# A change to a kernel

A Trainium2 kernel in Tile for eight cores. Each change is traced through the code before it is run; then its result is given, and at the end why.

## The inputs

From the reference program:

~~~python
kernel_name = 'mk_adaln_d1_jaxref_r8_f686fd'
~~~

The reference program's inputs, by name, type and shape, before any split over the cores:

~~~text
L0_attn_x: bfloat16 [8, 256, 128]
L0_attn_norm_w: bfloat16 [128]
L0_attn_in_proj_w: bfloat16 [772, 128]
L0_attn_conv_w: bfloat16 [256, 4]
L0_attn_conv_b: bfloat16 [256]
L0_attn_A_log: bfloat16 [4]
L0_attn_D: bfloat16 [4]
L0_attn_dt_bias: bfloat16 [4]
L0_attn_out_proj_w: bfloat16 [128, 256]
L0_ffn_norm_gamma: bfloat16 [128]
L0_ffn_slot_norm_gamma: bfloat16 [128]
L0_ffn_slot_embeds: bfloat16 [8, 64, 128]
L0_ffn_w1: bfloat16 [8, 128, 512]
L0_ffn_b1: bfloat16 [8, 512]
L0_ffn_w2: bfloat16 [8, 512, 128]
L0_ffn_b2: bfloat16 [8, 128]
L0_c: bfloat16 [8, 128]
L0_wmod: bfloat16 [128, 768]
~~~

## The kernel

This version passes the check below.

~~~python
import math
import concourse.bass as bass
from concourse import mybir
from concourse.libnrt import ArmIdentity, PhysicalAddress
from concourse.replica_groups import get_dma_mask_from_physical
F32 = mybir.dt.float32
BF = mybir.dt.bfloat16
ACT = mybir.ActivationFunctionType
ALU = mybir.AluOpType
CORES = ("core_a", "core_b", "hbm")
def input_shard_spec():
    return {"L0_attn_x": (CORES, None, None), "L0_c": (CORES, None)}
def bc(ap, axis, n):
    ap = ap.unsqueeze(axis)
    shape = list(ap.shape)
    shape[axis] = n
    return ap.to_broadcast(shape)
def kernel(tc, ins, outs):
    nc = tc.nc
    x_d = ins["L0_attn_x"]
    out = outs[0]
    V, S, T, G, SY = nc.vector, nc.scalar, nc.tensor, nc.gpsimd, nc.sync
    from contextlib import ExitStack
    with ExitStack() as ctx:
        ctx.enter_context(nc.allow_low_precision(reason="bf16 matmul operands"))
        sb = ctx.enter_context(tc.sbuf_pool(name="sbuf", bufs=1))
        ps = ctx.enter_context(tc.psum_pool(name="psum", bufs=1))
        def tile(shape, dt, name):
            return sb.tile(shape, dt, name=name)
        def bank(b, name, dt=F32):
            return ps.tile([128, 512 if dt == F32 else 1024], dt, name=name, tag="b%d" % b)
        ctx.enter_context(tc.manual_schedule())
        wip = ins["L0_attn_in_proj_w"]
        ccol = tile([128, 1], BF, "ccol")
        xt = tile([128, 2, 128], BF, "xt")
        cw = tile([128, 2, 4], BF, "cw")
        wix = tile([128, 2, 128], BF, "wix")
        wmod = tile([128, 768], BF, "wmod")
        wib = tile([128, 2, 128], BF, "wib")
        wiz = tile([128, 2, 128], BF, "wiz")
        wdt = tile([4, 128], BF, "wdt")
        dtb = tile([1, 4], BF, "dtb")
        cb = tile([1, 256], BF, "cb")
        alog = tile([128, 4], BF, "alog")
        dsk = tile([128, 4], BF, "dsk")
        wo = tile([128, 256], BF, "wo")
        se = tile([128, 4, 128], BF, "se")
        w1 = tile([128, 8, 512], BF, "w1")
        w2 = tile([128, 8, 4, 128], BF, "w2")
        b1 = tile([8, 512], BF, "b1")
        b2 = tile([8, 128], BF, "b2")
        def row(ap):
            return ap.rearrange("(o d) -> o d", o=1)
        def col(name, key):
            t = tile([128, 1], BF, name)
            SY.dma_start(out=t[:], in_=ins[key].rearrange("(d o) -> d o", o=1))
            return t
        SY.dma_start(out=xt[:], in_=x_d[0].rearrange("(p j) d -> p j d", j=2))
        S.dma_start(out=ccol[:], in_=ins["L0_c"].rearrange("o d -> d o"))
        S.preload_act_table_set("natural_log_exp_and_others")
        SY.dma_start(out=wmod[:], in_=ins["L0_wmod"][:, :])
        SY.dma_start(out=cw[:], in_=ins["L0_attn_conv_w"].rearrange("(p c) k -> p c k", c=2))
        SY.dma_start(out=wix[:], in_=wip[256:512, :].rearrange("(p c) d -> p c d", c=2))
        nw = col("nw", "L0_attn_norm_w")
        SY.dma_start(out=wdt[:], in_=wip[768:772, :])
        SY.dma_start(out=wib[:], in_=wip[512:768, :].rearrange("(c p) d -> p c d", c=2))
        SY.dma_start(out=wiz[:], in_=wip[0:256, :].rearrange("(p c) d -> p c d", c=2))
        SY.dma_start(out=dtb[:], in_=row(ins["L0_attn_dt_bias"]))
        SY.dma_start(out=cb[:], in_=row(ins["L0_attn_conv_b"]))
        SY.dma_start(out=alog[:], in_=row(ins["L0_attn_A_log"]).to_broadcast([128, 4]))
        SY.dma_start(out=dsk[:], in_=row(ins["L0_attn_D"]).to_broadcast([128, 4]))
        SY.dma_start(out=wo[:], in_=ins["L0_attn_out_proj_w"][:, :])
        SY.dma_start(out=se[:], in_=ins["L0_ffn_slot_embeds"].rearrange("(c e) s d -> (e s) c d", e=2))
        gam = col("gam", "L0_ffn_norm_gamma")
        sgam = col("sgam", "L0_ffn_slot_norm_gamma")
        for h in range(2):
            SY.dma_start(out=w1[:, 4 * h : 4 * h + 4, :], in_=ins["L0_ffn_w1"][4 * h : 4 * h + 4].rearrange("e d h -> d e h"))
        SY.dma_start(out=b1[:], in_=ins["L0_ffn_b1"][:, :])
        SY.dma_start(out=b2[:], in_=ins["L0_ffn_b2"][:, :])
        for h in range(2):
            SY.dma_start(out=w2[:, 4 * h : 4 * h + 4], in_=ins["L0_ffn_w2"][4 * h : 4 * h + 4].rearrange("e (p c) d -> p e c d", c=4))
        zer = tile([128, 512], BF, "zer")
        ones = tile([128, 128], BF, "ones")
        V.memset(zer[:], 0.0)
        V.memset(ones[:], 1.0)
        wscr = [bank(7, "wscr")]
        def warm(n, w=512):
            for _ in range(n):
                T.matmul(wscr[-1][:, 0:w], lhsT=zer[:, 0:128], rhs=zer[:, 0:w], start=True, stop=True)
        warm(6)
        warm(1, 256)
        hnT = tile([128, 259], BF, "hnT")
        V.memset(hnT[:, 0:3], 0.0)
        onesm = tile([128, 128], BF, "onesm")
        V.memset(onesm[:], 1.0 / 128.0)
        eps5 = tile([128, 1], F32, "eps5")
        V.memset(eps5[:], 1e-5)
        eps6 = tile([128, 1], F32, "eps6")
        V.memset(eps6[:], 1e-6)
        big = 2.0**30
        rbig = 2.0**15
        CAP = 1e12 * math.sqrt(128.0)
        l2b = tile([128, 1], F32, "l2b")
        V.memset(l2b[:], 0.5 * math.log(big) + 0.5 * math.log(128.0))
        ident = tile([128, 128], BF, "ident")
        U = tile([128, 128], BF, "U")
        nU = tile([128, 128], BF, "nU")
        mpos = tile([128, 128], BF, "mpos")
        SU = tile([128, 128], BF, "SU")
        hot = tile([8, 8, 64], BF, "hot")
        G.affine_select(out=ident[:], in_=ones[:], compare_op=ALU.is_equal, fill=0.0, base=0, pattern=[[-1, 128]], channel_multiplier=1)
        G.affine_select(out=mpos[:], in_=zer[:, 0:128], compare_op=ALU.is_ge, fill=1e30, base=0, pattern=[[1, 128]], channel_multiplier=-1)
        G.affine_select(out=U[:], in_=ones[:], compare_op=ALU.is_ge, fill=0.0, base=0, pattern=[[1, 128]], channel_multiplier=-1)
        G.affine_select(out=SU[:], in_=ones[:], compare_op=ALU.is_ge, fill=0.0, base=-1, pattern=[[-1, 128]], channel_multiplier=1)
        G.tensor_scalar_mul(nU[:], U[:], -1.0)
        st1 = tile([128, 2, 6], F32, "st1")
        mv1 = tile([128, 2, 2], F32, "mv1")
        rs1 = tile([128, 2], F32, "rs1")
        xh1 = tile([128, 2, 128], BF, "xh1")
        ec = tile([128, 1], F32, "ec")
        sc = tile([128, 1], BF, "sc")
        nwf = tile([128, 1], F32, "nwf")
        dgc = tile([128, 2, 4, 128], BF, "dgc")
        mod = tile([128, 6], F32, "mod")
        c1 = tile([128, 2], F32, "c1")
        modv = mod[:].rearrange("p (b k) -> p b k", b=2)
        hT = tile([128, 2, 128], BF, "hT")
        sqT = tile([128, 2, 128], BF, "sqT")
        lnr = tile([128, 2, 128], F32, "lnr")
        rb = tile([128, 2, 128], BF, "rb")
        WxT = tile([128, 4, 128, 2], BF, "WxT")
        WdT = tile([128, 4], BF, "WdT")
        WbT = tile([128, 2, 128], BF, "WbT")
        WzT = tile([128, 128, 2], BF, "WzT")
        gv = modv[:, :, 2]
        ga_abs = tile([128, 2], F32, "ga_abs")
        sg = tile([128, 2], F32, "sg")
        gate = tile([128, 2], F32, "gate")
        dga = tile([128, 128], BF, "dga")
        dgah = tile([128, 128], BF, "dgah")
        dgg = tile([128, 2, 128], BF, "dgg")
        dgsb = tile([128, 128], BF, "dgsb")
        dgD = tile([128, 4, 128], BF, "dgD")
        pm = bank(0, "pm")
        pT1 = [bank(1, "pT10", BF), bank(2, "pT11", BF)]
        pwx = [bank(3, "pwx0"), bank(4, "pwx1")]
        pwb = bank(5, "pwb")
        pwd = bank(6, "pwd")
        for j in range(2):
            V.bn_stats(st1[:, j, :], xt[:, j, :])
        for j in range(2):
            V.bn_aggr(mv1[:, j, :], st1[:, j, :])
        S.activation(ec[:], ccol[:], ACT.Exp, scale=-1.0)
        V.tensor_scalar_add(ec[:], ec[:], 1.0)
        V.reciprocal(ec[:], ec[:])
        V.tensor_mul(sc[:], ec[:], ccol[:])
        cwf = tile([128, 2, 4], F32, "cwf")
        V.tensor_copy(cwf[:], cw[:])
        S.activation(rs1[:], mv1[:, :, 1], ACT.Ln, bias=eps5[:])
        S.activation(rs1[:], rs1[:], ACT.Exp, scale=-0.5)
        for c, k in ((1, 3), (0, 0), (0, 1), (0, 2), (0, 3)):
            G.tensor_scalar(dgc[:, c, k, :], ident[:], cwf[:, c, k : k + 1], 1.0, op0=ALU.mult, op1=ALU.mult)
        for k in range(3):
            S.activation(dgc[:, 1, k, :], ident[:], ACT.Copy, scale=cwf[:, 1, k : k + 1])
        for j in range(6):
            T.matmul(pm[:, j : j + 1], lhsT=wmod[:, 128 * j : 128 * j + 128], rhs=sc[:], start=True, stop=True)
        warm(1, 256)
        for j in range(2):
            V.tensor_scalar(xh1[:, j, :], xt[:, j, :], mv1[:, j, 0:1], rs1[:, j : j + 1], op0=ALU.subtract, op1=ALU.mult)
            T.transpose(pT1[j][:, 0:128], xh1[:, j, :], ident[:])
            warm(1, 256 + 128 * j)
            if j == 0:
                V.tensor_scalar_add(c1[:], pm[:, 0:6].rearrange("p (b k) -> p b k", b=2)[:, :, 1], 1.0)
                V.tensor_copy(mod[:], pm[:, 0:6])
        for j in range(2):
            V.tensor_scalar(hT[:, j, :], pT1[j][:, 0:128], c1[:, 0:1], mod[:, 0:1], op0=ALU.mult, op1=ALU.add)
            S.activation(sqT[:, j, :], hT[:, j, :], ACT.Square)
        V.tensor_copy(nwf[:], nw[:])
        T.matmul(pwd[:, 0:4], lhsT=wdt[:], rhs=ident[0:4, 0:4], start=True, stop=True)
        pms = [bank(0, "pms0"), bank(1, "pms1")]
        T.matmul(pms[0][:, 0:128], lhsT=onesm[:], rhs=sqT[:, 0, :], start=True, stop=True)
        T.matmul(pwx[1][:], lhsT=wix[:, 1, :], rhs=dgc[:, 1], start=True, stop=True)
        for i in range(2):
            T.matmul(pwb[:, 128 * i : 128 * i + 128], lhsT=wib[:, i, :], rhs=ident[:], start=True, stop=True)
        T.matmul(pms[1][:, 0:128], lhsT=onesm[:], rhs=sqT[:, 1, :], start=True, stop=True)
        T.matmul(pwx[0][:], lhsT=wix[:, 0, :], rhs=dgc[:, 0], start=True, stop=True)
        for j in range(2):
            S.activation(lnr[:, j, :], pms[j][:, 0:128], ACT.Ln, bias=eps6[:])
        for j in range(2):
            S.activation(rb[:, j, :], lnr[:, j, :], ACT.Exp, scale=-0.5)
        pwz = bank(2, "pwz")
        for i in range(2):
            T.matmul(pwz[:, 128 * i : 128 * i + 128], lhsT=wiz[:, i, :], rhs=ident[:], start=True, stop=True)
        V.scalar_tensor_tensor(ga_abs[:], in0=gv, scalar=-1.0, in1=gv, op0=ALU.mult, op1=ALU.max)
        V.tensor_scalar(sg[:], gv, 0.0, None, op0=ALU.is_ge)
        V.tensor_scalar_mul(WxT[:, :, :, 1], pwx[1][:].rearrange("d (k p) -> d k p", k=4), nwf[:])
        V.tensor_scalar_mul(WdT[:], pwd[:, 0:4], nwf[:])
        hnv = hnT[:, 3:259].rearrange("d (p j) -> d j p", j=2)
        for j in range(2):
            V.tensor_mul(hnv[:, j, :], hT[:, j, :], rb[:, j, :])
        V.tensor_scalar_mul(WbT[:].rearrange("d c p -> d (c p)"), pwb[:, 0:256], nwf[:])
        eA = tile([128, 4], F32, "eA")
        S.activation(eA[:], alog[:], ACT.Exp)
        S.activation(WxT[:, :, :, 0], pwx[0][:].rearrange("d (k p) -> d k p", k=4), ACT.Copy, scale=nwf[:])
        G.tensor_scalar(sg[:], sg[:], 2.0, -1.0, op0=ALU.mult, op1=ALU.add)
        G.tensor_scalar_max(ga_abs[:], ga_abs[:], 0.25)
        G.tensor_mul(gate[:], ga_abs[:], sg[:])
        G.tensor_scalar(dgah[:], ident[:], gate[:, 0:1], 0.5, op0=ALU.mult, op1=ALU.mult)
        for h in range(4):
            G.tensor_scalar(dgD[:, h, :], ident[:], dsk[:, h : h + 1], 0.5, op0=ALU.mult, op1=ALU.mult)
        for dst, src in ((dga[:], gate[:, 0:1]), (dgg[:, 0, :], gate[:, 1:2]), (dgg[:, 1, :], mod[:, 4:5]), (dgsb[:], mod[:, 3:4])):
            G.tensor_scalar(dst, ident[:], src, 1.0, op0=ALU.mult, op1=ALU.mult)
        ones1 = ones[0:1, :]
        segs = [bank(0, "seg0"), bank(1, "seg1")]
        sgx = bank(5, "segx")
        for i in range(2):
            T.matmul(segs[i][:], lhsT=ident[:], rhs=bc(mpos[:], 1, 4), start=True, stop=False, skip_group_check=True)
        pxc = bank(4, "pxc")
        pdtb = bank(6, "pdt")
        for i in range(2):
            T.matmul(pdtb[:, 4 * i : 4 * i + 4], lhsT=ones1, rhs=dtb[:], start=i == 0, stop=False, skip_group_check=True)
        for i in range(2):
            T.matmul(pxc[:, 256 * i : 256 * i + 256], lhsT=ones1, rhs=cb[:], start=i == 0, stop=False, skip_group_check=True)
        for i in range(2):
            T.matmul(pdtb[:, 4 * i : 4 * i + 4], lhsT=hnT[:, 3 + 128 * i : 131 + 128 * i], rhs=WdT[:], start=False, stop=True, skip_group_check=True)
        pdt = pdtb[:, 0:8]
        pbc = [bank(3, "pbc0"), bank(7, "pbc1")]
        wscr.append(None)
        for i in range(2):
            T.matmul(pbc[i][:, 0:256], lhsT=WbT[:, i, :], rhs=hnT[:, 3:259], start=True, stop=True)
        dtm = tile([128, 8], F32, "dtm")
        dte = tile([128, 8], F32, "dte")
        dt = tile([128, 2, 4], F32, "dt")
        dtf = dt[:].rearrange("p i h -> p (i h)")
        abf = tile([128, 2, 4], BF, "abf")
        dth = tile([128, 2, 4], F32, "dth")
        edt = tile([128, 4], F32, "edt")
        BC = tile([128, 512], BF, "BC")
        thx = tile([128, 2, 256], BF, "thx")
        u = tile([128, 2, 4, 64], BF, "u")
        xdt = tile([128, 2, 4, 64], BF, "xdt")
        xde = tile([128, 4, 64], BF, "xde")
        e0 = tile([128, 4], F32, "e0")
        Gt = tile([128, 384], BF, "Gt")
        L = [tile([128, 4, 128], BF, "L%d" % q) for q in range(3)]
        M = [tile([128, 4, 128], BF, "M%d" % q) for q in range(3)]
        thz = tile([128, 512], F32, "thz")
        sz = tile([128, 512], F32, "sz")
        V.tensor_scalar_min(dtm[:], pdt, 30.0)
        S.activation(dte[:], dtm[:], ACT.Exp)
        S.activation(dte[:], dte[:], ACT.Ln, bias=1.0)
        S.preload_act_table_set("exp_and_others")
        V.tensor_max(dtf, dte[:], pdt)
        V.tensor_mul(abf[:], dt[:], bc(eA[:], 1, 2))
        V.tensor_scalar_mul(dth[:], dt[:], 0.5)
        V.tensor_copy(BC[:, 0:256], pbc[0][:, 0:256])
        V.tensor_copy(BC[:, 256:512], pbc[1][:, 0:256])
        V.tensor_scalar_mul(WzT[:].rearrange("d p c -> d c p"), pwz[:, 0:256].rearrange("d (c p) -> d c p", c=2), nwf[:])
        def xproj(i):
            o = pxc[:, 256 * i : 256 * i + 256]
            for k in range(4):
                T.matmul(o, lhsT=hnT[:, 128 * i + k : 128 * i + k + 128], rhs=WxT[:, k].rearrange("d p c -> d (p c)"), start=False, stop=k == 3, skip_group_check=True)
        def seg(sgm, i):
            for h in range(4):
                T.matmul(sgm[:, 128 * h : 128 * h + 128], lhsT=abf[:, i, h : h + 1].to_broadcast([128, 128]), rhs=U[:], start=sgm is sgx and h == 0, stop=sgm is sgx and h == 3, skip_group_check=True)
            if sgm is not sgx:
                T.matmul(sgm[:], lhsT=nU[:], rhs=bc(abf[:, i, :], 2, 128), start=False, stop=True, skip_group_check=True)
        xproj(0)
        xproj(1)
        pe0 = bank(6, "pe0")[:, 0:4]
        T.matmul(pe0, lhsT=SU[:], rhs=abf[:, 0, :], start=True, stop=True)
        seg(segs[0], 0)
        pg = bank(3, "pg")
        T.matmul(pg[:, 0:256], lhsT=BC[:, 0:128], rhs=BC[:, 256:512], start=True, stop=True)
        T.matmul(pg[:, 256:384], lhsT=BC[:, 128:256], rhs=BC[:, 384:512], start=True, stop=True)
        seg(sgx, 1)
        pz = bank(2, "pz")
        WzF = WzT[:].rearrange("d p c -> d (p c)")
        for c in range(2):
            T.matmul(pz[:, 256 * c : 256 * c + 256], lhsT=WzF[:, 128 * c : 128 * c + 128], rhs=hnT[:, 3:259], start=True, stop=True)
        seg(segs[1], 1)
        pwo = bank(7, "pwo")
        for c in range(2):
            T.matmul(pwo[:, 128 * c : 128 * c + 128], lhsT=wo[:, 128 * c : 128 * c + 128], rhs=dgah[:], start=True, stop=True)
        pcg = bank(6, "pcg")
        T.matmul(pcg[:, 0:256], lhsT=ones[:], rhs=dgg[:].rearrange("p k d -> p (k d)"), start=True, stop=False, skip_group_check=True)
        T.matmul(pcg[:, 128:256], lhsT=ones[:], rhs=ident[:], start=False, stop=True, skip_group_check=True)
        S.activation(thx[:, 0, :], pxc[:, 0:256], ACT.Tanh, scale=0.5)
        S.activation(thx[:, 1, :], pxc[:, 256:512], ACT.Tanh, scale=0.5)
        S.activation(e0[:], pe0, ACT.Exp, scale=-1.0)
        S.activation(L[0][:].rearrange("p h t -> p (h t)"), segs[0][:], ACT.Exp, scale=-1.0)
        S.activation(L[1][:].rearrange("p h t -> p (h t)"), sgx[:], ACT.Exp, scale=-1.0)
        S.activation(L[2][:].rearrange("p h t -> p (h t)"), segs[1][:], ACT.Exp, scale=-1.0)
        S.activation(thz[:], pz[:], ACT.Tanh, scale=0.5)
        V.tensor_copy(Gt[:, 0:128], pg[:, 0:128])
        for i in range(2):
            V.scalar_tensor_tensor(u[:, i].rearrange("p h q -> p (h q)"), in0=thx[:, i, :], scalar=1.0, in1=pxc[:, 256 * i : 256 * i + 256], op0=ALU.add, op1=ALU.mult)
        V.tensor_mul(edt[:], e0[:], dth[:, 0, :])
        V.tensor_copy(Gt[:, 128:384], pg[:, 128:384])
        G.tensor_mul(xdt[:, 0], u[:, 0], bc(dth[:, 0, :], 2, 64))
        G.tensor_mul(xde[:], u[:, 0], bc(edt[:], 2, 64))
        G.tensor_mul(xdt[:, 1], u[:, 1], bc(dth[:, 1, :], 2, 64))
        V.tensor_mul(M[0][:], L[0][:], bc(Gt[:, 0:128], 1, 4))
        V.tensor_mul(M[1][:], L[1][:], bc(Gt[:, 128:256], 1, 4))
        for c in range(2):
            V.tensor_mul(M[2][:, 2 * c : 2 * c + 2], L[2][:, 2 * c : 2 * c + 2], bc(Gt[:, 256:384], 1, 2))
        V.scalar_tensor_tensor(sz[:], in0=thz[:], scalar=1.0, in1=pz[:], op0=ALU.add, op1=ALU.mult)
        G.affine_select(out=hot[:], in_=bc(ones[0:8, 0:64], 1, 8), compare_op=ALU.is_equal, fill=0.0, base=0, pattern=[[-1, 8], [0, 64]], channel_multiplier=1)
        gs = tile([128, 2], F32, "gs")
        G.tensor_scalar_mul(gs[:, 0:1], gam[:], rbig)
        G.tensor_mul(gs[:, 1:2], gs[:, 0:1], sgam[:])
        py = [bank(4, "py0"), bank(3, "py1")]
        def ymm(q, h, first=False, last=False):
            p0 = 64 * (h % 2)
            lo = 0 if q in (0, 2) else 128
            lhs = {0: u[:, 0, h, :], 1: u[:, 1, h, :], 2: xdt[:, 0, h, :], 3: xde[:, h, :], 4: xdt[:, 1, h, :]}[q]
            rhs = dgD[:, h, :] if q < 2 else M[q - 2][:, h, :]
            T.matmul(py[h // 2][p0 : p0 + 64, lo : lo + 128], lhsT=lhs, rhs=rhs, start=first, stop=last, skip_group_check=True)
        for q in range(4):
            for h in range(4):
                ymm(q, h, first=q == 0)
        for h in range(4):
            ymm(4, h, last=True)
        WoT = tile([128, 2, 128], BF, "WoT")
        S.copy(WoT[:].rearrange("p c d -> p (c d)"), pwo[:, 0:256])
        cgb = tile([128, 2, 128], F32, "cgb")
        S.copy(cgb[:].rearrange("p k d -> p (k d)"), pcg[:, 0:256])
        S.preload_act_table_set("natural_log_exp_and_others")
        yg = tile([128, 2, 256], BF, "yg")
        for c in range(2):
            V.tensor_mul(yg[:, c, :], py[c][:, 0:256], sz[:, 256 * c : 256 * c + 256])
        ssq = tile([128, 4], F32, "ssq")
        junk = tile([128, 128], F32, "junk")
        for c in range(4):
            S.activation(junk[:], se[:, c, :], ACT.Square, accum_out=ssq[:, c : c + 1])
        wscr.append(bank(7, "wscr2"))
        po = [bank(2, "po0"), bank(6, "po1")]
        ygv = yg[:].rearrange("p c (t j) -> p c j t", j=2)
        for j in range(2):
            T.matmul(po[j][:, 0:128], lhsT=ident[:], rhs=xt[:, j, :], start=True, stop=False)
            T.matmul(po[j][:, 0:128], lhsT=hT[:, j, :], rhs=dga[:], start=False, stop=False)
        for c in range(2):
            for j in range(2):
                T.matmul(po[j][:, 0:128], lhsT=ygv[:, c, j, :], rhs=WoT[:, c, :], start=False, stop=c == 1)
        phT = [bank(0, "phT0"), bank(1, "phT1")]
        for j in range(2):
            T.matmul(phT[j][:, 0:128], lhsT=dgsb[:], rhs=ones[:], start=True, stop=False)
        warm(7)
        st2 = tile([128, 2, 6], F32, "st2")
        mv2 = tile([128, 2, 2], F32, "mv2")
        rs2 = tile([128, 2], F32, "rs2")
        xcc = tile([128, 2, 128], BF, "xcc")
        dgr2 = tile([128, 2, 128], BF, "dgr2")
        sn = tile([128, 4, 128], BF, "sn")
        snT = tile([128, 4, 128], BF, "snT")
        sq2 = tile([128, 2, 128], BF, "sq2")
        r2 = tile([128, 2, 128], F32, "r2")
        xnT = tile([128, 256], BF, "xnT")
        x1 = tile([128, 2, 128], F32, "x1")
        S.activation(ssq[:], ssq[:], ACT.Ln, scale=big)
        S.activation(ssq[:], ssq[:], ACT.Exp, scale=-0.5, bias=l2b[:])
        for j in range(2):
            V.bn_stats(st2[:, j, :], po[j][:, 0:128])
        for j in range(2):
            V.bn_aggr(mv2[:, j, :], st2[:, j, :])
        S.activation(rs2[:], mv2[:, :, 1], ACT.Ln, bias=eps5[:])
        S.activation(rs2[:], rs2[:], ACT.Exp, scale=-0.5)
        for j in range(2):
            V.scalar_tensor_tensor(xcc[:, j, :], in0=po[j][:, 0:128], scalar=mv2[:, j, 0:1], in1=cgb[:, 1, :], op0=ALU.subtract, op1=ALU.mult)
        G.tensor_scalar_min(ssq[:], ssq[:], CAP)
        for c in (2, 3):
            G.tensor_scalar(sn[:, c, :], se[:, c, :], ssq[:, c : c + 1], 1.0, op0=ALU.mult, op1=ALU.mult)
        pss = [bank(3, "pss0"), bank(4, "pss1")]
        psn = bank(5, "psn", BF)
        for j in range(2):
            V.tensor_scalar_mul(dgr2[:, j, :], ident[:], rs2[:, j : j + 1])
            T.matmul(phT[j][:, 0:128], lhsT=xcc[:, j, :], rhs=dgr2[:, j, :], start=False, stop=True)
            S.activation(sq2[:, j, :], phT[j][:, 0:128], ACT.Square)
        warm(2, 256)
        for c in (0, 1):
            V.tensor_scalar_mul(sn[:, c, :], se[:, c, :], ssq[:, c : c + 1])
        for j in range(2):
            T.matmul(pss[j][:, 0:128], lhsT=onesm[:], rhs=sq2[:, j, :], start=True, stop=True)
        for c in range(4):
            T.transpose(psn[:, 128 * c : 128 * c + 128], sn[:, c, :], ident[:])
        warm(3)
        for j in range(2):
            S.copy(x1[:, j, :], po[j][:, 0:128])
        for j in range(2):
            S.activation(r2[:, j, :], pss[j][:, 0:128], ACT.Ln, scale=big)
        for j in range(2):
            S.activation(r2[:, j, :], r2[:, j, :], ACT.Exp, scale=-0.5)
        V.tensor_scalar_mul(snT[:].rearrange("d c p -> d (c p)"), psn[:, 0:512], gs[:, 1:2])
        for j in range(2):
            V.scalar_tensor_tensor(xnT[:, 128 * j : 128 * j + 128], in0=r2[:, j, :], scalar=CAP / rbig, in1=phT[j][:, 0:128], op0=ALU.min, op1=ALU.mult)
        snF = snT[:].rearrange("d c p -> d (c p)")
        plt = [bank(2 + c, "plt%d" % c) for c in range(4)]
        pl = [bank(6, "pl0"), bank(7, "pl1")]
        def logits_T(c):
            for j in range(2):
                T.matmul(plt[c][:, 128 * j : 128 * j + 128], lhsT=snT[:, c, :], rhs=xnT[:, 128 * j : 128 * j + 128], start=j == 0, stop=j == 1, skip_group_check=True)
        def logits(c):
            for j in range(2):
                T.matmul(pl[c][:, 128 * j : 128 * j + 128], lhsT=xnT[:, 128 * j : 128 * j + 128], rhs=snT[:, c, :], start=j == 0, stop=False, skip_group_check=True)
        logits_T(0)
        logits_T(1)
        pxn = bank(1, "pxn", BF)
        for j in range(2):
            T.transpose(pxn[:, 128 * j : 128 * j + 128], xnT[:, 128 * j : 128 * j + 128], ident[:])
        logits_T(2)
        logits_T(3)
        logits(0)
        logits(1)
        xn = tile([128, 2, 129], BF, "xn")
        V.memset(xn[:, :, 128:129], 1.0)
        S.copy(xn[:, :, 0:128], pxn[:, 0:256].rearrange("p (j d) -> p j d", j=2))
        cmx = tile([128, 4], F32, "cmx")
        dgm = tile([128, 4, 128], BF, "dgm")
        rmx = tile([128, 2], F32, "rmx")
        rrs = tile([128, 2], F32, "rrs")
        E = tile([128, 4, 2, 128], BF, "E")
        P2n = tile([128, 2, 512], BF, "P2n")
        P2 = tile([128, 4, 256], BF, "P2")
        for c in range(4):
            V.tensor_reduce(cmx[:, c : c + 1], plt[c][:, 0:256], axis=mybir.AxisListType.X, op=ALU.max, negate=True)
            G.tensor_scalar(dgm[:, c, :], ident[:], cmx[:, c : c + 1], 1.0, op0=ALU.mult, op1=ALU.mult)
        pl += [bank(2, "pl2"), bank(3, "pl3")]
        plr = [bank(0, "plr0"), bank(1, "plr1")]
        def logits_r(j):
            T.matmul(plr[j][:], lhsT=xnT[:, 128 * j : 128 * j + 128], rhs=snF, start=True, stop=True)
        def dispatch(c):
            T.matmul(pl[c][:, 0:256], lhsT=ones[:], rhs=bc(dgm[:, c, :], 1, 2), start=False, stop=True, skip_group_check=True)
            S.activation(E[:, c].rearrange("p j e -> p (j e)"), pl[c][:, 0:256], ACT.Exp)
        def combine_w(j):
            V.tensor_reduce(rmx[:, j : j + 1], plr[j][:], axis=mybir.AxisListType.X, op=ALU.max, negate=True)
            S.activation(P2n[:, j, :], plr[j][:], ACT.Exp, bias=rmx[:, j : j + 1])
        logits_r(0)
        dispatch(0)
        logits(2)
        dispatch(1)
        logits_r(1)
        dispatch(2)
        combine_w(0)
        logits(3)
        dispatch(3)
        combine_w(1)
        S.preload_act_table(ACT.Gelu)
        hotF = hot[:].rearrange("e g s -> e (g s)")
        w1v = w1[:].rearrange("d e (p c) -> d e c p", c=4)
        b1v = b1[:].rearrange("e (p c) -> e c p", c=4)
        psl = [bank(5, "psl0"), bank(4, "psl1")]
        pst = [bank(2, "pst0", BF), None]
        ph = {(0, 0): bank(6, "ph00"), (0, 1): bank(7, "ph01"), (1, 0): bank(0, "ph10"), (1, 1): bank(1, "ph11")}
        rcs = tile([128, 2, 2], F32, "rcs")
        slN = tile([128, 2, 2, 128], BF, "slN")
        slT = tile([128, 2, 256], BF, "slT")
        H = tile([128, 2, 4, 256], BF, "H")
        def slots(q):
            for cc in range(2):
                for j in range(2):
                    T.matmul(psl[q][:, 129 * cc : 129 * cc + 129], lhsT=E[:, 2 * q + cc, j, :], rhs=xn[:, j, :], start=cc == 0 and j == 0, stop=cc == 1 and j == 1, skip_group_check=True)
            ps3 = psl[q][:, 0:258].rearrange("p (c d) -> p c d", c=2)
            V.reciprocal(rcs[:, q, :], ps3[:, :, 128])
            V.tensor_mul(slN[:, q], ps3[:, :, 0:128], bc(rcs[:, q, :], 2, 128))
        def slots_T(q):
            for cc in range(2):
                T.transpose(pst[q][:, 128 * cc : 128 * cc + 128], slN[:, q, cc, :], ident[:])
            V.tensor_scalar_mul(slT[:, q, :], pst[q][:, 0:256], gs[:, 0:1])
        def bias1(q):
            for cp in range(2):
                for cc in range(2):
                    T.matmul(ph[q, cp][:, 256 * cc : 256 * cc + 256], lhsT=b1v[:, 2 * cp + cc, :], rhs=hotF[:, 256 * q : 256 * q + 256], start=cc == 0, stop=False, skip_group_check=True)
        def expert1(q):
            for cp in range(2):
                for cc in range(2):
                    for e in range(4):
                        T.matmul(ph[q, cp][:, 256 * cc + 64 * e : 256 * cc + 64 * e + 64], lhsT=w1v[:, 4 * q + e, 2 * cp + cc, :], rhs=slT[:, q, 64 * e : 64 * e + 64], start=False, stop=cc == 1 and e == 3, skip_group_check=True)
                S.activation(H[:, q, 2 * cp : 2 * cp + 2, :].rearrange("p c s -> p (c s)"), ph[q, cp][:], ACT.Gelu)
        def rowsum(j):
            V.tensor_reduce(rrs[:, j : j + 1], P2n[:, j, :], axis=mybir.AxisListType.X, op=ALU.add)
        slots(0)
        bias1(0)
        rowsum(0)
        slots_T(0)
        slots(1)
        wscr.append(bank(3, "wscr3"))
        warm(1, 256)
        expert1(0)
        rowsum(1)
        pst[1] = bank(2, "pst1", BF)
        slots_T(1)
        bias1(1)
        expert1(1)
        V.reciprocal(rrs[:], rrs[:])
        for j in range(2):
            V.tensor_scalar_mul(P2n[:, j, :], P2n[:, j, :], rrs[:, j : j + 1])
        pP = bank(3, "pP", BF)
        for j in range(2):
            for c in range(4):
                T.transpose(pP[:, 256 * c + 128 * j : 256 * c + 128 * j + 128], P2n[:, j, 128 * c : 128 * c + 128], ident[:])
        V.tensor_copy(P2[:].rearrange("p c n -> p (c n)"), pP[:])
        peo = [bank(5, "peo0"), bank(4, "peo1")]
        for c in range(4):
            T.matmul(peo[c // 2][:, 128 * (c % 2) : 128 * (c % 2) + 128], lhsT=hot[:, 2 * c : 2 * c + 2, :], rhs=b2[:], start=c % 2 == 0, stop=False, skip_group_check=True)
        eo = tile([128, 4, 128], BF, "eo")
        pf = bank(2, "pf")
        def expert2(q):
            for c in range(4):
                for e in range(4):
                    p0, pr = 64 * (e % 2), e // 2
                    T.matmul(peo[q][p0 : p0 + 64, 128 * pr : 128 * pr + 128], lhsT=H[:, q, c, 64 * e : 64 * e + 64], rhs=w2[:, 4 * q + e, c, :], start=False, stop=c == 3 and e >= 2, skip_group_check=True)
            V.tensor_mul(eo[:, 2 * q : 2 * q + 2], peo[q][:, 0:256].rearrange("p (c d) -> p c d", c=2), bc(cgb[:, 0, :], 1, 2))
        def combine(q):
            for j in range(2):
                for c in (2 * q, 2 * q + 1):
                    T.matmul(pf[:, 128 * j : 128 * j + 128], lhsT=P2[:, c, 128 * j : 128 * j + 128], rhs=eo[:, c, :], start=j == 0 and c == 0, stop=c == 3, skip_group_check=True)
        expert2(0)
        expert2(1)
        combine(0)
        combine(1)
        res = tile([128, 2, 128], BF, "res")
        V.tensor_add(res[:].rearrange("p j d -> p (j d)"), pf[:, 0:256], x1[:].rearrange("p j d -> p (j d)"))
        phys = {}
        for k in range(512):
            a = ArmIdentity(k, n=512)
            phys[a.node_id_4, a.logical] = a.pa.phys
        def route(arm, r):
            base = arm.logical - arm.logical % 8
            return phys[arm.node_id_4, base + r], phys[arm.node_id_4, base]
        every = tile([128, 7, 256], BF, "every")
        halves = [slice(0, 64), slice(64, 128)]
        resf = res[:].rearrange("p j d -> p (j d)")
        with tc.collective(replica_groups=[list(range(8))], shared_outs=[every[:]], sems=2) as cc:
            for arm in tc.SwitchCoreId([mybir.EngineType.Pool, mybir.EngineType.SP]):
                r = arm.logical % 8
                if r == 0:
                    cc.wait_entry_barrier(synchronizes=[])
                    total = 0
                    for k in range(1, 8):
                        total += bin(get_dma_mask_from_physical(*route(arm, k))).count("1")
                    SY.dma_start(out=out[0].rearrange("(p j) d -> p (j d)", j=2), in_=resf)
                    for h, half in enumerate(halves):
                        cc.wait_inc(cc.sems[h], total, acquire=[every[half]])
                        SY.dma_start(out=out[1:8].rearrange("b (p j) d -> p b (j d)", j=2)[half], in_=every[half])
                else:
                    me, dst = route(arm, r)
                    pa = PhysicalAddress.from_phys(dst)
                    for h, half in enumerate(halves):
                        cc.remote_dma(every[half, r - 1, :], resf[half], remote_sem=cc.sems[h], pid=pa.pnc, routing_id=pa.rid, dma_engine_mask=get_dma_mask_from_physical(me, dst))
~~~

## The check

Each version is built for the chip and then run in the instruction-level simulator with its race detector on. The run must end, and the outputs must be finite and agree with the reference within bounds. A version can fail by a data race, a semaphore race, a deadlock, NaN or inf, wrong values, a read of memory that it has not written, or a refusal by the build. The simulator fills memory that was never written with NaN and refuses most reads of bytes that still belong to an earlier tile. Tile gives a tile its slot at its first write; tiles of one tag take their slots in the order in which the code first writes them, while other ready work may be reordered; a deadlock over slots is found when the kernel is built. The race detector takes semaphore waits and drains, with what follows from them, as order. Queue order serves between TensorE's matmuls and transposes, except in the row-tile case below; on another engine it does not order a compute instruction's write after an earlier compute instruction's read, whatever the distance. It also counts as data races, when nothing orders them, two engines on one PSUM bank and 32-partition quadrant, reads included; two matmuls from different row tiles of one tiling mode into one bank and quadrant; and two Pool instructions in which different Q7 cores both read or both write the same 16 partitions, the cores being counted from each operand's start partition. A wait on an engine's compute instruction covers its earlier compute instructions. Most reads of SBUF or PSUM bytes last written under another tensor's name are refused, padding included.

## Change 1, to the kernel above

~~~diff
--- before.py
+++ after.py
@@ -47,8 +47,8 @@
         se = tile([128, 4, 128], BF, "se")
         w1 = tile([128, 8, 512], BF, "w1")
         w2 = tile([128, 8, 4, 128], BF, "w2")
-        b1 = tile([8, 512], BF, "b1")
-        b2 = tile([8, 128], BF, "b2")
+        b1 = tile([128, 512], BF, "b1")
+        b2 = tile([128, 128], BF, "b2")
         def row(ap):
             return ap.rearrange("(o d) -> o d", o=1)
         def col(name, key):
@@ -75,10 +75,11 @@
         sgam = col("sgam", "L0_ffn_slot_norm_gamma")
         for h in range(2):
             SY.dma_start(out=w1[:, 4 * h : 4 * h + 4, :], in_=ins["L0_ffn_w1"][4 * h : 4 * h + 4].rearrange("e d h -> d e h"))
-        SY.dma_start(out=b1[:], in_=ins["L0_ffn_b1"][:, :])
-        SY.dma_start(out=b2[:], in_=ins["L0_ffn_b2"][:, :])
         for h in range(2):
             SY.dma_start(out=w2[:, 4 * h : 4 * h + 4], in_=ins["L0_ffn_w2"][4 * h : 4 * h + 4].rearrange("e (p c) d -> p e c d", c=4))
+        for k in range(4):
+            SY.dma_start(out=b1[32 * k : 32 * k + 8, :], in_=ins["L0_ffn_b1"][:, :])
+            SY.dma_start(out=b2[32 * k : 32 * k + 8, :], in_=ins["L0_ffn_b2"][:, :])
         zer = tile([128, 512], BF, "zer")
         ones = tile([128, 128], BF, "ones")
         V.memset(zer[:], 0.0)
@@ -107,7 +108,6 @@
         nU = tile([128, 128], BF, "nU")
         mpos = tile([128, 128], BF, "mpos")
         SU = tile([128, 128], BF, "SU")
-        hot = tile([8, 8, 64], BF, "hot")
         G.affine_select(out=ident[:], in_=ones[:], compare_op=ALU.is_equal, fill=0.0, base=0, pattern=[[-1, 128]], channel_multiplier=1)
         G.affine_select(out=mpos[:], in_=zer[:, 0:128], compare_op=ALU.is_ge, fill=1e30, base=0, pattern=[[1, 128]], channel_multiplier=-1)
         G.affine_select(out=U[:], in_=ones[:], compare_op=ALU.is_ge, fill=0.0, base=0, pattern=[[1, 128]], channel_multiplier=-1)
@@ -305,7 +305,9 @@
         for c in range(2):
             V.tensor_mul(M[2][:, 2 * c : 2 * c + 2], L[2][:, 2 * c : 2 * c + 2], bc(Gt[:, 256:384], 1, 2))
         V.scalar_tensor_tensor(sz[:], in0=thz[:], scalar=1.0, in1=pz[:], op0=ALU.add, op1=ALU.mult)
-        G.affine_select(out=hot[:], in_=bc(ones[0:8, 0:64], 1, 8), compare_op=ALU.is_equal, fill=0.0, base=0, pattern=[[-1, 8], [0, 64]], channel_multiplier=1)
+        hot2 = tile([128, 128], BF, "hot2")
+        for c in range(4):
+            G.tensor_copy(hot2[32 * c : 32 * c + 8, :].rearrange("e (g s) -> e g s", g=2), bc(ident[32 * c : 32 * c + 8, 34 * c : 34 * c + 2], 2, 64))
         gs = tile([128, 2], F32, "gs")
         G.tensor_scalar_mul(gs[:, 0:1], gam[:], rbig)
         G.tensor_mul(gs[:, 1:2], gs[:, 0:1], sgam[:])
@@ -325,14 +327,14 @@
         S.copy(WoT[:].rearrange("p c d -> p (c d)"), pwo[:, 0:256])
         cgb = tile([128, 2, 128], F32, "cgb")
         S.copy(cgb[:].rearrange("p k d -> p (k d)"), pcg[:, 0:256])
+        ssq = tile([128, 4], F32, "ssq")
+        junk = tile([128, 128], F32, "junk")
+        for c in range(4):
+            S.activation(junk[:], se[:, c, :], ACT.Square, accum_out=ssq[:, c : c + 1])
         S.preload_act_table_set("natural_log_exp_and_others")
         yg = tile([128, 2, 256], BF, "yg")
         for c in range(2):
             V.tensor_mul(yg[:, c, :], py[c][:, 0:256], sz[:, 256 * c : 256 * c + 256])
-        ssq = tile([128, 4], F32, "ssq")
-        junk = tile([128, 128], F32, "junk")
-        for c in range(4):
-            S.activation(junk[:], se[:, c, :], ACT.Square, accum_out=ssq[:, c : c + 1])
         wscr.append(bank(7, "wscr2"))
         po = [bank(2, "po0"), bank(6, "po1")]
         ygv = yg[:].rearrange("p c (t j) -> p c j t", j=2)
@@ -357,19 +359,21 @@
         r2 = tile([128, 2, 128], F32, "r2")
         xnT = tile([128, 256], BF, "xnT")
         x1 = tile([128, 2, 128], F32, "x1")
-        S.activation(ssq[:], ssq[:], ACT.Ln, scale=big)
-        S.activation(ssq[:], ssq[:], ACT.Exp, scale=-0.5, bias=l2b[:])
         for j in range(2):
             V.bn_stats(st2[:, j, :], po[j][:, 0:128])
         for j in range(2):
             V.bn_aggr(mv2[:, j, :], st2[:, j, :])
         S.activation(rs2[:], mv2[:, :, 1], ACT.Ln, bias=eps5[:])
+        S.activation(ssq[:], ssq[:], ACT.Ln, scale=big)
         S.activation(rs2[:], rs2[:], ACT.Exp, scale=-0.5)
+        S.activation(ssq[:], ssq[:], ACT.Exp, scale=-0.5, bias=l2b[:])
         for j in range(2):
             V.scalar_tensor_tensor(xcc[:, j, :], in0=po[j][:, 0:128], scalar=mv2[:, j, 0:1], in1=cgb[:, 1, :], op0=ALU.subtract, op1=ALU.mult)
         G.tensor_scalar_min(ssq[:], ssq[:], CAP)
         for c in (2, 3):
             G.tensor_scalar(sn[:, c, :], se[:, c, :], ssq[:, c : c + 1], 1.0, op0=ALU.mult, op1=ALU.mult)
+        for j in range(2):
+            S.copy(x1[:, j, :], po[j][:, 0:128])
         pss = [bank(3, "pss0"), bank(4, "pss1")]
         psn = bank(5, "psn", BF)
         for j in range(2):
@@ -384,8 +388,6 @@
         for c in range(4):
             T.transpose(psn[:, 128 * c : 128 * c + 128], sn[:, c, :], ident[:])
         warm(3)
-        for j in range(2):
-            S.copy(x1[:, j, :], po[j][:, 0:128])
         for j in range(2):
             S.activation(r2[:, j, :], pss[j][:, 0:128], ACT.Ln, scale=big)
         for j in range(2):
@@ -445,9 +447,10 @@
         dispatch(3)
         combine_w(1)
         S.preload_act_table(ACT.Gelu)
-        hotF = hot[:].rearrange("e g s -> e (g s)")
         w1v = w1[:].rearrange("d e (p c) -> d e c p", c=4)
         b1v = b1[:].rearrange("e (p c) -> e c p", c=4)
+        def hot(k, e, n):
+            return bc(ident[32 * k : 32 * k + 8, 32 * k + e : 32 * k + e + n], 2, 64)
         psl = [bank(5, "psl0"), bank(4, "psl1")]
         pst = [bank(2, "pst0", BF), None]
         ph = {(0, 0): bank(6, "ph00"), (0, 1): bank(7, "ph01"), (1, 0): bank(0, "ph10"), (1, 1): bank(1, "ph11")}
@@ -467,9 +470,10 @@
                 T.transpose(pst[q][:, 128 * cc : 128 * cc + 128], slN[:, q, cc, :], ident[:])
             V.tensor_scalar_mul(slT[:, q, :], pst[q][:, 0:256], gs[:, 0:1])
         def bias1(q):
-            for cp in range(2):
-                for cc in range(2):
-                    T.matmul(ph[q, cp][:, 256 * cc : 256 * cc + 256], lhsT=b1v[:, 2 * cp + cc, :], rhs=hotF[:, 256 * q : 256 * q + 256], start=cc == 0, stop=False, skip_group_check=True)
+            for cc in range(2):
+                for cp in range(2):
+                    k = 2 * cc + cp
+                    T.matmul(ph[q, cp][:, 256 * cc : 256 * cc + 256], lhsT=b1v[32 * k : 32 * k + 8, 2 * cp + cc, :], rhs=hot(k, 4 * q, 4), start=cc == 0, stop=False, skip_group_check=True)
         def expert1(q):
             for cp in range(2):
                 for cc in range(2):
@@ -490,18 +494,19 @@
         pst[1] = bank(2, "pst1", BF)
         slots_T(1)
         bias1(1)
+        peo = [bank(5, "peo0"), bank(4, "peo1")]
+        for c in (0, 2, 1, 3):
+            T.matmul(peo[c // 2][:, 128 * (c % 2) : 128 * (c % 2) + 128], lhsT=hot2[32 * c : 32 * c + 8, :], rhs=b2[32 * c : 32 * c + 8, :], start=c % 2 == 0, stop=False, skip_group_check=True)
         expert1(1)
         V.reciprocal(rrs[:], rrs[:])
         for j in range(2):
             V.tensor_scalar_mul(P2n[:, j, :], P2n[:, j, :], rrs[:, j : j + 1])
-        pP = bank(3, "pP", BF)
+        pP = [bank(3, "pP0", BF), bank(6, "pP1", BF)]
         for j in range(2):
             for c in range(4):
-                T.transpose(pP[:, 256 * c + 128 * j : 256 * c + 128 * j + 128], P2n[:, j, 128 * c : 128 * c + 128], ident[:])
-        V.tensor_copy(P2[:].rearrange("p c n -> p (c n)"), pP[:])
-        peo = [bank(5, "peo0"), bank(4, "peo1")]
-        for c in range(4):
-            T.matmul(peo[c // 2][:, 128 * (c % 2) : 128 * (c % 2) + 128], lhsT=hot[:, 2 * c : 2 * c + 2, :], rhs=b2[:], start=c % 2 == 0, stop=False, skip_group_check=True)
+                T.transpose(pP[j][:, 128 * c : 128 * c + 128], P2n[:, j, 128 * c : 128 * c + 128], ident[:])
+        V.tensor_copy(P2[:, :, 0:128], pP[0][:, 0:512].rearrange("p (c n) -> p c n", c=4))
+        S.copy(P2[:, :, 128:256], pP[1][:, 0:512].rearrange("p (c n) -> p c n", c=4))
         eo = tile([128, 4, 128], BF, "eo")
         pf = bank(2, "pf")
         def expert2(q):
~~~

### Trace

1. The diff, in order.
- `b1` becomes `[128, 512]` and `b2` `[128, 128]`, both BF.
- Their two loads become eight, at partitions 32k..32k+7, behind the `w2` loads.
- `hot` and its `affine_select` go; `hot2 [128, 128]` is filled by four `G.tensor_copy` from `ident`.
- The four Square activations into `ssq` move before the table preload.
- The `ssq` Ln/Exp interleave with those of `rs2`; the `x1` copies from `po` (banks 2, 6) move earlier.
- `hotF` becomes a function `hot(k, e, n)` over `ident`.
- `bias1` takes its operands from partitions 32k and swaps its loops; it writes banks 6, 7 for q=0 and 0, 1 for q=1.
- The `peo` bias matmuls (banks 5, 4) move before `expert1(1)` and use partitions 32c.
- `pP` splits into bank 3 and bank 6, copied out by V and by S.

2. Loads. Who writes `b1[32k : 32k + 8]`? For k=0,1,2,3 the DMAs write partitions 0-7, 32-39, 64-71 and 96-103. `bias1` reads exactly `b1v[32k : 32k + 8, ...]`, and `peo` reads `b2[32c : 32c + 8, :]`. The unwritten partitions between are never operands, and Tile puts the DMA wait before each reader. `b1v` keeps index 2cp+cc in 0..3 and 128 columns. Growth in space is nil, since a tile reserves its bytes on all partitions. This closes.

3. Selector values. `ident[p, c]` is 1 where p equals c. `hot(k, e, n)` reads rows 32k+i and columns 32k+e+g, so it is 1 where i = e+g. For q=1, k=3 that is columns 100..103: experts 4 to 7, each repeated 64 times, width 4·64 = 256, matching the output. `hot2` at c reads columns 34c..34c+1, which is 32c+2c: c=0 gives experts 0, 1; c=1 columns 34, 35, experts 2, 3; c=3 columns 102, 103, experts 6, 7. These agree with the old `hot[:, 2 * c : 2 * c + 2, :]`. Values are right.

4. Pool copies. Source and destination both start at 32c with 8 partitions, in SBUF. `hot2` is read only on the written rows. Do cores counted from the start partition matter? At c=1 the first core serves partitions 32-39 of `ident`, while full-width Pool instructions serve those with the third. The neighbouring `G.tensor_mul` calls on `xdt` and `xde` are such full-width instructions, and so are earlier diagonal builds such as `dgD`. Whether a wait on another engine's result lies between was not followed to the end. This stays a secondary possibility.

5. Moved ACT work. `junk` and `ssq` are written after `cgb`, and the data source `se` is a loaded input. The Trainium skill (ScalarE: Activation LUTs) says cheap functions recur as filler across sets, and that the back end places a load before any activation needing one. `rs2` and `ssq` are distinct tiles; each Ln precedes its own Exp, and `G.tensor_scalar_min` follows both. The `x1` copies read `po`, still live, since `plt0` (bank 2) and `pl0` (bank 6) are first written later. V also reads these banks, but Tile serializes two engines on one bank. Closed.

6. Split of `pP`. Bank 6 goes `ph00`, then `pP1`: the Gelu in `expert1(0)` was the last reader of `ph00`, in code ahead of the new first write. Bank 3 goes `wscr3`, then `pP0`. Each j writes 4·128 = 512 BF columns, within 1024. The two copies write disjoint halves of `P2`, columns 0:128 and 128:256. For `peo`, bank 4 held `psl1`, whose readers are in `slots(1)`, ahead of the moved block. Bank 5's `psl0` ended in `slots(0)`. No slot cycle appears.

7. `bias1(0)` run by hand. `k = 2 * cc + cp`.
- cc=0, cp=0: k=0, operands at partitions 0-7, output `ph00` bank 6, columns 0:256, start.
- cc=0, cp=1: k=1, partitions 32-39, bank 7, start.
- cc=1, cp=0: k=2, partitions 64-71, bank 6, columns 256:512.
- cc=1, cp=1: k=3, partitions 96-103, bank 7.

K is 8 and M is 128, so each is a 32-row tile at row 32k over all columns: one tiling mode, four row tiles. Each output covers all four quadrants of its bank.

8. Are the k=0 and k=2 writes into bank 6 ordered? The columns are disjoint, but the bank and quadrants are the same. The loop swap puts one matmul, k=1, between them. The Trainium skill (PSUM — Partial Sum Buffer) says different row tiles may not access one bank at the same time and leaves the synchronization to software; it reports a collision or silently wrong sums. Its TensorE page does say matmuls start and complete in program order, yet the measured tiles start about 4 ns apart and run together, so one matmul between is no separation. Queue order is what Tile relies on within TensorE, and the check does not accept that across row tiles.

9. Does any wait intervene? The k=2 matmul needs its `b1` load, `ident` (already produced) and bank 6, taken over at k=0. None of these depends on k=0 finishing, and no other engine reads `ph00` until the Gelu. There is no semaphore from k=0 back to TensorE. The pair is unordered. The same holds for k=1 and k=3 in bank 7, and for `bias1(1)` in banks 0 and 1.

10. The `peo` block: order (0, 2, 1, 3). c=0 writes bank 5 from row tile 0, c=2 bank 4 from row 64, c=1 bank 5 from row 32, c=3 bank 4 from row 96. Again K=8 and M=128 throughout, and again no reader between c=0 and c=1. It is a second instance of the same pattern.

11. Would the old code have had this? There every K=8 operand started at partition 0, so all lay in one row tile, and the K=128 matmuls that follow in these banks are in another tiling mode. The pattern arrives with the 32k offsets.

12. Would the build refuse first? Start partitions 0/32/64/96 are legal, `lhsT` and `rhs` start alike, and 256 fp32 columns stay inside a bank. Nothing printed refuses it.

13. Weighing: values, slots and loads hold up. The row-tile pair in bank 6 is unordered on any schedule and is met in `bias1(0)`; the Pool question in step 4 would be the same class. The forecast is a data race in the form of a PSUM bank conflict between row tiles.

Verdict before the run: it fails with a data race (chance of passing: 5 in 100).

### Result

The version failed with a data race.

~~~text
concourse.bass_interp.WorkerRaceCondition: Worker process crashed during simulation: 1 (exit code 1), 2 (exit code 1), 3 (exit code 1), 4 (exit code 1), 5 (exit code 1), 6 (exit code 1), 7 (exit code 1), 8 (exit code 1)
Worker 1 raised bass_rust.PsumBankConflict: PSUM bank conflict (core 0): PE WRITE(ph00_588) and the earlier PE WRITE(ph00_588) both use PSUM bank 7, partitions 0-31, and nothing orders them: the earlier instruction is PE instruction #294 and engine PE is only synchronized with PE instructions through #274. PSUM collision: two Tensor Engine matmuls from different row tiles (stationary operands at SBUF partitions 0 and 64, tiling mode 32x128) write the same PSUM bank quadrant (partitions 0-127 and 0-127) without ordering. The PE array runs different row tiles of one tiling mode concurrently; on  [cut]
Prior Instruction I-602 :  PE Matmult out=[dt.float32@ph00_588_set:[[512, 128], [1, 256]]] in=[dt.bfloat16@ident_175_set:[[128, 8], [1, 4], [0, 64]], dt.bfloat16@b1_118_set:[[512, 8], [4, 128]]] start_tensor_calc=True stop_tensor_calc=False tile_size=(32, 128) tile_position=(0, 0) ldweights=False  layer=timed_kernel
Current Instruction I-604 :  PE Matmult out=[dt.float32@ph00_588_set+256:[[512, 128], [1, 256]]] in=[dt.bfloat16@ident_175_set+8256:[[128, 8], [1, 4], [0, 64]], dt.bfloat16@b1_118_set+32769:[[512, 8], [4, 128]]] start_tensor_calc=False stop_tensor_calc=False tile_size=(32, 128) tile_position=(64, 0) ldweights=False  layer=timed_kernel
Prior Instruction Traceback:
File "kernel.py", line 486, in kernel
bias1(0)
File "kernel.py", line 476, in bias1
T.matmul(ph[q, cp][:, 256 * cc : 256 * cc + 256], lhsT=b1v[32 * k : 32 * k + 8, 2 * cp + cc, :], rhs=hot(k, 4 * q, 4), start=cc == 0, stop=False, skip_group_check=True)
~~~

## Trying a fix

Steps 7 to 9 found it: I-602 (row tile 0) and I-604 (row tile 64) both write `ph00`, tag `b6`, physical bank 7; PE is synchronized only through #274, not #294. Step 10's `peo` pairs match. Each bank needs one row tile. The message is cut after "concurrently; on".

~~~diff
--- before.py
+++ after.py
@@ -80,4 +80,5 @@
         for k in range(4):
             SY.dma_start(out=b1[32 * k : 32 * k + 8, :], in_=ins["L0_ffn_b1"][:, :])
+        for k in range(2):
             SY.dma_start(out=b2[32 * k : 32 * k + 8, :], in_=ins["L0_ffn_b2"][:, :])
         zer = tile([128, 512], BF, "zer")
@@ -306,7 +307,7 @@
             V.tensor_mul(M[2][:, 2 * c : 2 * c + 2], L[2][:, 2 * c : 2 * c + 2], bc(Gt[:, 256:384], 1, 2))
         V.scalar_tensor_tensor(sz[:], in0=thz[:], scalar=1.0, in1=pz[:], op0=ALU.add, op1=ALU.mult)
-        hot2 = tile([128, 128], BF, "hot2")
-        for c in range(4):
-            G.tensor_copy(hot2[32 * c : 32 * c + 8, :].rearrange("e (g s) -> e g s", g=2), bc(ident[32 * c : 32 * c + 8, 34 * c : 34 * c + 2], 2, 64))
+        hot2 = tile([128, 256], BF, "hot2")
+        for k in range(2):
+            G.tensor_copy(hot2[32 * k : 32 * k + 8, :].rearrange("e (g s) -> e g s", g=4), bc(ident[32 * k : 32 * k + 8, 36 * k : 36 * k + 4], 2, 64))
         gs = tile([128, 2], F32, "gs")
         G.tensor_scalar_mul(gs[:, 0:1], gam[:], rbig)
@@ -473,5 +474,5 @@
             for cc in range(2):
                 for cp in range(2):
-                    k = 2 * cc + cp
+                    k = 2 * q + cp
                     T.matmul(ph[q, cp][:, 256 * cc : 256 * cc + 256], lhsT=b1v[32 * k : 32 * k + 8, 2 * cp + cc, :], rhs=hot(k, 4 * q, 4), start=cc == 0, stop=False, skip_group_check=True)
         def expert1(q):
@@ -497,5 +498,6 @@
         peo = [bank(5, "peo0"), bank(4, "peo1")]
         for c in (0, 2, 1, 3):
-            T.matmul(peo[c // 2][:, 128 * (c % 2) : 128 * (c % 2) + 128], lhsT=hot2[32 * c : 32 * c + 8, :], rhs=b2[32 * c : 32 * c + 8, :], start=c % 2 == 0, stop=False, skip_group_check=True)
+            k = c // 2
+            T.matmul(peo[k][:, 128 * (c % 2) : 128 * (c % 2) + 128], lhsT=hot2[32 * k : 32 * k + 8, 128 * (c % 2) : 128 * (c % 2) + 128], rhs=b2[32 * k : 32 * k + 8, :], start=c % 2 == 0, stop=False, skip_group_check=True)
         expert1(1)
         V.reciprocal(rrs[:], rrs[:])
~~~

Each `ph` and `peo` bank now takes its K=8 matmuls from one row tile, while neighbours still alternate tiles and banks. `36 * k` selects experts 0 to 3 and 4 to 7. `hot2` grows by 256 bytes per partition. The remaining risk is step 4's Pool question; the failed run executed such copies before `bias1(0)`, since `dispatch` waits for later Pool work, and reported nothing, so it weighs little. Chance of passing: 85 in 100.

The patched version passed the check.

The pass confirms that one row tile for the K=8 matmuls of each `ph` and `peo` bank meets the check; the patched version was not run on a chip. One row tile per bank was not strictly needed, as the try put it: a real ordering between the two tiles would also have met the rule. The patch cures the fault and adds no wait. It gives up part of the spread: each `bias1` call and the `peo` block now use two row tiles, not four, and `hot2` and `b2` are filled only at partitions 0-7 and 32-39. The `peo` hunks were not tested alone.

## Why change 1 failed

The deciding rule is in the message and in the PSUM page of the Trainium skill: different row tiles of one tiling mode may not write one bank and quadrant without synchronization, and queue order does not serve. In the original kernel every K=8 operand started at partition 0, so all these matmuls shared one row tile.

A chip would be exposed to the fault too: the skill reports error 1004 for such pairs at four or more fp32 columns, and each of the two writes has 256.

The trace in hindsight. The forecast before the run was right, by the right cause. Steps 7 to 9 decided it. The "bank 6" of those steps and step 13 is the tag `b6`, which the build placed in another physical bank.

Step 10's second instance was not reached by the run. The patched version lacks it, since each `peo` tile keeps one row group.

Step 4 left its Pool doubt unfinished. The patched version keeps a copy at partitions 32-39 and meets no race, which settles that start for the checker. It drops the copies at 64 and 96. In the failing version those stood ahead of Pool work that `dispatch` waits for, and no race was reported before `bias1(0)`.

To carry over. When small-K matmuls are spread over start partitions 0/32/64/96 to run together, list for each PSUM bank and quadrant every row tile that writes it. Two row tiles of one mode that write one bank and quadrant need a real ordering, which an intervening matmul to another bank does not give.
